# A change to a kernel

A Trainium2 kernel in raw Bass. Each change is traced through the code before it is run; then its result is given, and at the end why.

## The kernel

This version passes the check below. Parts that the changes do not touch are left out, as marked.

~~~python
from contextlib import ExitStack
import concourse.bass as bass
from concourse import mybir
ALU = mybir.AluOpType
ACT = mybir.ActivationFunctionType
AX = mybir.AxisListType
F32 = mybir.dt.float32
BF16 = mybir.dt.bfloat16
FP16 = mybir.dt.float16
I32 = mybir.dt.int32
F32R = mybir.dt.float32r
P = 128
ROUND = 1.5 * 2.0 ** 23
# ... lines 14 to 17 left out
class Count:
    def __init__(self, sem):
        self.sem, self.value = sem, 0
    def up(self, by=1):
        self.value += by
        return self.sem, by
    def now(self):
        return self.sem, self.value
def over(ap, axis, n):
    shape = list(ap.shape)
    shape.insert(axis, n)
    return ap.unsqueeze(axis).broadcast_to(shape)
# ... lines 30 to 33 left out
def build(nc, ins, out):
    N, D = ins["x"].shape
    E = ins["src"].shape[0]
    HEADS, C = ins["L0_gnn_att"].shape
    F = ins["L0_gnn_W1"].shape[1]
    LAYERS = ins["L1_gnn_W"].shape[0]
    NB = -(-N // P)
    NP = NB * P
    LAST = N - (NB - 1) * P
    KC = D // P
    FC = F // P
    EP = 125
    EJ = E // EP
    LOW = 32
    HIGH = NP // LOW
    HPB = P // LOW
    PACK = 2048
    PAIR = 2 * P
    NG = (E + NB * (PAIR - 1)) // PAIR
    NC = 2 * NG
    SG = P // HEADS
    SK = NC // SG
    RUN = SK * P
# ... lines 57 to 60 left out
    SPLITS = 2
    TW = D + HEADS
    ZRING = 2
    QUAD = 2 * PAIR
# ... lines 65 to 76 stand in the diff
        def sb(name, shape, dt=F32):
            return ctx.enter_context(nc.sbuf_tensor(name, shape, dt))
        left_table = nc.dram_tensor("left_table", (NP, TW), F32, kind="Internal").ap()
        bank = ctx.enter_context(nc.psum_tensor("bank", [P, 8, 512], F32))
# ... lines 81 to 83 left out
        iota = sb("iota", [P, max(NC, EJ)])
        minus_own = sb("minus_own", [P, 1])
        is_head = sb("is_head", [P, HEADS])
        is_run = sb("is_run", [P, SG])
# ... lines 88 to 112 left out
        SIZE = (nc.sbuf_usable_end - arena_at) // 32 * 8
        arena = sb("arena", [P, SIZE])
        class Plan:
            def __init__(self, at, end=SIZE, base=arena):
                self.at, self.end, self.base = at, end, base
            def room(self, words):
                assert self.at + words <= self.end, (self.at, words, self.end)
                self.at += words
                return self.at - words
            def take(self, *shape, dt=F32):
                size = 1
                for n in shape:
                    size *= n
                words = size if dt in (F32, I32) else -(-size // 2)
                at = self.room(words)
                ap = self.base[:, at:at + words]
                if dt is not F32:
                    ap = ap.bitcast(dt)
                if len(shape) > 1:
                    names = " ".join(f"a{i}" for i in range(len(shape)))
                    ap = ap.rearrange(f"p ({names}) -> p {names}", **{f"a{i}": n for i, n in enumerate(shape)})
                return ap
            def rounded(self, name, *shape):
                size = 1
                for n in shape:
                    size *= n
                at = self.room(size)
                t = nc.alloc_sbuf_tensor_at(name, [P, *shape], F32R, offset=arena_at + 4 * at)
                return t[(slice(None),) * (1 + len(shape))]
        W1_AT = SIZE - KC * F
# ... lines 143 to 148 left out
        src_of = plan.take(NC, dt=I32)
        src_low = plan.take(NC)
        code = plan.take(NC)
        key = plan.take(NC)
# ... lines 153 to 158 left out
        plan = Plan(0, W1_AT - EARLY)
        xr_hi, xr_lo = plan.rounded("xr_hi", NB, D), plan.rounded("xr_lo", NB, D)
        linear = plan.rounded("linear", NB, 2, HEADS)
        after_right = plan.at
        w_left = plan.take(KC, D)
        w_right = plan.take(KC, D)
        trans = [plan.take(KC, P) for _ in range(3)]
        wa = plan.take(2, KC, HEADS)
        att_linear = plan.take(D)
        tile = [plan.take(TW) for _ in range(4)]
        scratch = plan.take(NG * (NB - 1) + NG + 4 * NC)
        ranked = Plan(W1_AT).take(HIGH * EJ)
        in_counts = lambda: Plan(0, NB * NP, counts[:, :, :].rearrange("p b n -> p (b n)"))
        sort = in_counts()
        digit = sort.take(EJ, dt=BF16)
        digits = sort.take(HIGH, EJ, dt=BF16)
# ... lines 175 to 193 stand in the diff
        rows_y = [plan.take(2, D) for _ in range(2)]
        gap_t = plan.take(QUAD)
        hot_t = [plan.rounded(f"hot_t{i}", QUAD) for i in range(2)]
        score = plan.take(NC, HEADS)
        plan = in_counts()
        key_rows = plan.take(SK, P)
# ... lines 200 to 203 left out
        ends = plan.take(4 * SG)
        small = plan.take(9 * SG)
        carry_rows = plan.take(2 * SG)
# ... lines 207 to 217 left out
        hot = [plan.take(P) for _ in range(4)]
# ... lines 219 to 255 left out
        rows3 = [plan.take(D) for _ in range(2)]
        PAD_FROM = LAST // 32 * 32
        R0 = slice(0, EP)
        H8 = slice(0, HEADS)
        edge_view = lambda ap: ap.rearrange("(p j) -> p j", j=EJ)
# ... lines 261 to 263 left out
        at = 0
        for name, n in (("L0_gnn_ln1_g", KC), ("L0_gnn_ln1_b", KC), ("L0_gnn_ln2_g", KC), ("L0_gnn_ln2_b", KC),
                        ("L1_gnn_ln_g", KC * LAYERS), ("L1_gnn_ln_b", KC * LAYERS), ("L0_gnn_b1", FC)):
            vectors[name] = at
            vector_rows.append((name, at, n))
            at += n
        assert at == VECTORS
        column = lambda name, k: columns[:, vectors[name] + k:vectors[name] + k + 1]
# ... lines 272 to 278 stand in the diff
            for _ in range(steps):
                next(program, None)
        def beside(program, steps, j):
            advance(program, (j + 1) * steps // EJ - j * steps // EJ)
# ... lines 283 to 297 left out
        d_again = [sem(f"again{i}_in") for i in range(DEPTH)]
        d_w2 = [sem(f"w2_{i}_in") for i in range(len(W2_PARTS) - 1)]
        d_x2, d_layer_w, d_layer_b, d_out = sem("x_again_in"), sem("layer_w_in"), sem("layer_b_in"), sem("rows_out")
        vo, ao, to, go = count("vector_order"), count("scalar_order"), count("tensor_order"), count("gpsimd_order")
# ... lines 302 to 309 stand in the diff
        att_split, att_weighted, att_folded = count("att_split"), count("att_weighted"), count("att_folded")
        right_hi, right_split = count("right_hi"), count("right_split")
        twice_normed, biased = count("twice_normed"), count("biased")
        x_turned, trans_ready, projected, tile_ready = count("x_turned"), count("trans_ready"), count("projected"), count("tile_ready")
        slots_ready, keys_laid, keys_turned, keys_copied = count("slots_ready"), count("keys_laid"), count("keys_turned"), count("keys_copied")
        halves_ready, z_primed, local_spread, hot_t_ready = count("halves_ready"), count("z_primed"), count("local_spread"), count("hot_t_ready")
        seeded, rows_added, rows_weighted, pair_scored = count("seeded"), count("rows_added"), count("rows_weighted"), count("pair_scored")
        sources_kept, linear_added, targets_kept = count("sources_kept"), count("linear_added"), count("targets_kept")
        scores_laid, scores_turned, ends_laid, ends_summed = count("scores_laid"), count("scores_turned"), count("ends_laid"), count("ends_summed")
        carries_laid, carries_spread, shifted_down, exp_ready = count("carries_laid"), count("carries_spread"), count("shifted_down"), count("exp_ready")
        exp_turned, agg_zero, weights_ready = count("exp_turned"), count("agg_zero"), count("weights_ready")
        message, hot_ready, tile_summed, sums_added = count("message"), count("hot_ready"), count("tile_summed"), count("sums_added")
        edge_hots, pair_counted, counts_copied, counts_apart = count("edge_hots"), count("pair_counted"), count("counts_copied"), count("counts_apart")
        in_degree, den_ready, att_added, att_added_pool = count("in_degree"), count("den_ready"), count("att_added"), count("att_added_pool")
        normed, rows_turned, rows_moved, rows_hi, rows_lo, rest_added = count("normed"), count("rows_turned"), count("rows_moved"), count("rows_hi"), count("rows_lo"), count("rest_added")
# ... lines 325 to 332 left out
        def sync(s):
            s.dma_start(src_in[R0, :], edge_view(ins["src"])).then_inc(d_edges, 16)
            s.dma_start(dst_in[R0, :], edge_view(ins["dst"])).then_inc(d_edges, 16)
            s.dma_start(x_in[:, 0:NB - 1, :], ins["x"][0:(NB - 1) * P, :].rearrange("(b p) d -> p b d", p=P)).then_inc(d_x, 16)
            s.wait_ge(padded.sem, 1)
            s.dma_start(x_in[0:LAST, NB - 1, :], ins["x"][(NB - 1) * P:N, :]).then_inc(d_x, 16)
            for name, at, n in vector_rows:
                src = ins[name]
                if len(src.shape) == 2:
                    src = src.rearrange("l d -> (l d)")
                s.dma_start(columns_in[at:at + n, :], src.rearrange("(k p) -> k p", p=P)).then_inc(d_vectors, 16)
# ... lines 344 to 348 left out
            for b in range(NB):
                s.wait_ge(tile_ready.sem, 2 * b + 1)
# ... lines 351 to 357 left out
            s.wait_ge(tile_summed.sem, NC)
# ... lines 359 to 389 left out
        def gpsimd(g):
            g.memset(x_in[PAD_FROM:P, NB - 1, :], 0.0).then_inc(*padded.up())
            g.wait_ge(*padded.now())
            g.iota(digits[:, DIGITS_BY_VECTOR:LOW, :], [[1, LOW - DIGITS_BY_VECTOR], [0, EJ]], base=DIGITS_BY_VECTOR, channel_multiplier=0,
                   allow_small_or_imprecise_dtypes=True).then_inc(*digits_low.up())
# ... lines 395 to 397 left out
            g.affine_select(out=ident[:, :], in_=ident[:, :], compare_op=ALU.not_equal, fill=1.0,
                            base=0, pattern=[[-1, P]], channel_multiplier=1)
            g.affine_select(out=earlier, in_=ones[:, :], compare_op=ALU.is_ge, fill=0.0,
                            base=-1, pattern=[[1, P]], channel_multiplier=-1)
            g.iota(iota[:, :], [[1, max(NC, EJ)]], base=0, channel_multiplier=0, allow_small_or_imprecise_dtypes=True)
# ... lines 403 to 408 stand in the diff
            g.wait_ge(d_w, 32)
            g.wait_ge(att_split.sem, 1)
            for p, w in zip(products, (w_left, w_right)):
                g.tensor_tensor(p.rearrange("p (k n) -> p k n", n=D), w, over(att_linear, 1, KC), ALU.mult).then_inc(*att_weighted.up())
            g.wait_ge(d_bias, 32)
            def split_right(b):
                g.wait_ge(right_hi.sem, b + 1)
                g.tensor_tensor(xr_lo[:, b, :], tile[2 * (b % 2) + 1][:, 0:D], as_float(xr_hi[:, b, :]), ALU.subtract)
                g.tensor_tensor(linear[:, b, 1, :], tile[2 * (b % 2) + 1][:, D:TW], as_float(linear[:, b, 0, :]), ALU.subtract).then_inc(*right_split.up())
            steps_done = 0
            for b in range(NB):
                g.wait_ge(twice_normed.sem, b + 1)
                g.tensor_tensor(state[:, b, :], state[:, b, :], gat_bias, ALU.add).then_inc(*biased.up())
                if b % TWO == TWO - 1:
# ... lines 423 to 440 stand in the diff
                    g.indirect_dma_start(out=gathered[n % DEPTH][:, i, :], out_offset=None, in_=left_table,
                                         in_offset=bass.IndirectOffsetOnAxis(ap=src_of[:, c:c + 1], axis=0)).then_inc(landed[n % DEPTH], 16)
            g.wait_ge(slots_ready.sem, 1)
# ... lines 444 to 456 left out
            for b in range(GROUP, NB):
                a3 = agg[:, b, :].rearrange("p (h c) -> p h c", c=C)
                g.tensor_tensor(a3, a3, over(agg_den[:, b, 0:HEADS], 2, C), ALU.mult).then_inc(*go.up())
# ... lines 460 to 471 left out
            for b in range(NB - 1, 0, -1):
                own_columns, before = counts[:, :, b * P:(b + 1) * P], counts[:, :, (b - 1) * P:b * P]
                g.tensor_tensor(own_columns, own_columns, before, ALU.subtract).then_inc(*counts_apart.up())
# ... lines 475 to 482 left out
        def tensor(t):
            def turn(rows_ap, psum, done):
                for k in range(KC):
                    ins_ = t.transpose(bank[:, psum, k * P:(k + 1) * P], rows_ap[:, k * P:(k + 1) * P], ident[:, :])
                ins_.then_inc(*done.up())
            def projections():
# ... lines 489 to 497 left out
                for b in range(NB):
# ... lines 499 to 501 left out
                    for side, w in enumerate((w_left, w_right)):
                        t.wait_ge(trans_ready.sem, b + 1)
                        t.wait_ge(d_w, 32)
                        if b:
                            t.wait_ge(tile_ready.sem, 2 * (b - 1) + side + 1)
# ... lines 507 to 510 left out
                        t.wait_ge(att_folded.sem, 2)
                        for k in range(KC):
                            ins_ = t.matmul(bank[:, 4 + side, 0:HEADS], trans[b % 3][:, k, :], wa[:, side, k, :], start=(k == 0), stop=(k == KC - 1))
                        ins_.then_inc(*projected.up())
# ... lines 515 to 527 stand in the diff
                t.matmul(bank[R0, 6, 0:radix], ones[R0, R0], shifted[R0, 0:radix], start=True, stop=False)
                t.matmul(bank[R0, 6, 0:radix], earlier[R0, R0], per_digit[R0, 0:radix], start=False, stop=True).then_inc(*digit_starts.up())
            t.wait_ge(constants.sem, 1)
            t.wait_ge(d_vectors, 16 * len(vector_rows))
            t.transpose(bank[:, 7, 0:VECTORS], columns_in[0:VECTORS, :], ident[0:VECTORS, 0:VECTORS]).then_inc(*vectors_turned.up())
            projecting = projections()
            digit_sums(LOW)
            advance(projecting, sum(NORM_STEPS) + LOW_STEPS)
            pick(0, EP, EJ, lambda j: beside(projecting, COLUMN_STEPS, j))
            advance(projecting, HIGH_STEPS)
            digit_sums(HIGH)
            t.wait_ge(base_ready.sem, 1)
            t.wait_ge(columns_ready.sem, 1)
            t.matmul(bank[:, 7, 0:HIGH], ones[R0, :], total[R0, 0:HIGH], start=True, stop=True).then_inc(*block_sums.up())
# ... lines 542 to 547 stand in the diff
            def spread_local(m):
                if m == 0:
                    t.wait_ge(halves_ready.sem, 1)
                if m >= 2:
                    t.wait_ge(hot_t_ready.sem, m - 1)
                for q in range(QUAD // P):
                    c = QUAD // P * m + q
                    ins_ = t.matmul(bank[:, 4 + m % 2, q * P:(q + 1) * P], local_half[:, c:c + 1].broadcast_to([P, P]), ident_half, start=True, stop=True)
                ins_.then_inc(*local_spread.up())
            def add_right(n):
                at = t.value_load(block_of[0:1, n:n + 1], min_val=0, max_val=NB - 1)
                t.wait_ge(hot_t_ready.sem, n // 2 + 1)
                t.wait_ge(seeded.sem, n + 1)
                for i in range(2):
                    mine = hot_t[n // 2 % 2][:, (n % 2 * 2 + i) * P:(n % 2 * 2 + i + 1) * P]
                    for part in (xr_hi, xr_lo):
                        ins_ = t.matmul(bank[:, 2 * (n % ZRING) + i, :], mine, part[:, bass.ds(at, 1), :].rearrange("p b n -> p (b n)"),
                                        start=False, stop=(part is xr_lo), skip_group_check=True)
                ins_.then_inc(*rows_added.up())
                for i in range(2):
# ... lines 568 to 572 left out
                    ins_ = t.matmul(bank[:, 6 + c // LINEAR_TILES % 2, at_column:at_column + 2 * HEADS], mine,
                                    linear[:, bass.ds(at, 1), :, :].rearrange("p b w h -> p (b w h)"), start=True, stop=True, skip_group_check=True)
                ins_.then_inc(*linear_added.up())
# ... lines 576 to 578 left out
            t.wait_ge(tile_ready.sem, 2 * NB)
            for k in range(2 * ZRING):
                ins_ = t.matmul(bank[:, k, :], iota_node[:, 0:P], iota_node[:, 0:512], start=True, stop=True)
            ins_.then_inc(*z_primed.up())
            t.wait_ge(right_split.sem, NB)
# ... lines 584 to 588 left out
            for k in range(SK):
                ins_ = t.transpose(flat[:, k * P:(k + 1) * P], score_rows[:, k, :], ident[:, :])
            ins_.then_inc(*scores_turned.up())
            t.wait_ge(ends_laid.sem, 1)
            t.matmul(bank[H8, 6, 0:4 * SG], is_head[:, :], ends, start=True, stop=True).then_inc(*ends_summed.up())
            t.wait_ge(carries_laid.sem, 1)
            t.matmul(bank[:, 6, 128:128 + 2 * SG], to_rows[:, :], carry_rows[H8, :], start=True, stop=True).then_inc(*carries_spread.up())
            t.wait_ge(exp_ready.sem, 1)
            for k in range(SK):
                ins_ = t.transpose(flat[:, k * P:(k + 1) * P], turned[:, k * P:(k + 1) * P], ident[:, :])
            ins_.then_inc(*exp_turned.up())
            for n in range(NG):
# ... lines 601 to 607 left out
                for i in range(2):
# ... lines 609 to 613 left out
                    t.matmul(bank[:, SUMS + n % 2, 0:HEADS + 1], hot[c % 4], weights[:, c, :], start=(i == 0), stop=(i == 1)).then_inc(*tile_summed.up())
                if n:
                    t.wait_ge(counts_copied.sem, n)
                for i in range(2):
                    c = 2 * n + i
                    t.wait_ge(edge_hots.sem, c + 1)
                    for at in range(0, NP, 512):
                        end = min(NP, at + 512)
                        ins_ = t.matmul(flat[:, COUNT_AT + at:COUNT_AT + end], low_hot[c % 4], code_hot[c % 4][:, at:end],
                                        start=(c == 0), stop=(c == NC - 1), skip_group_check=True)
                    if i:
                        ins_.then_inc(*pair_counted.up())
# ... lines 626 to 646 left out
            def hidden_product(n):
# ... lines 648 to 654 left out
                for i, (a, b, k) in enumerate(terms):
                    ins_ = t.matmul(bank[:, s, 0:cols], a[:, k, :], b[:, k, 0:cols], start=(i == 0), stop=(i == len(terms) - 1))
                ins_.then_inc(*hidden_done.up())
            def output_product(n):
# ... lines 659 to 661 left out
                for q, b in enumerate(blocks_of(g0)):
                    rows = rows_in(b)
                    if f == 0 and g0:
                        t.wait_ge(output_added.sem, g0 - GROUP + q + 1)
                    for i, (a, w) in enumerate(three((hidden_hi[s], hidden_lo[s]), (w2_hi[s], w2_lo[s]))):
                        ins_ = t.matmul(bank[0:rows, 2 + q, :], a[:, q * P:q * P + rows], w, start=(f == 0 and i == 0), stop=(f == FC - 1 and i == 2))
                ins_.then_inc(*output_done.up())
# ... lines 669 to 687 left out
            def project_of(i, b):
# ... lines 689 to 694 left out
                for n, (a, w, k) in enumerate(terms):
                    ins_ = t.matmul(bank[:, 6 + s, :], a[:, k, :], w[:, k, :], start=(n == 0), stop=(n == len(terms) - 1))
                ins_.then_inc(*conv_projected.up())
# ... lines 698 to 700 left out
            def convolutions(exact):
                def aggregate(i, b, first, end):
# ... lines 703 to 708 left out
                    for s in range(first, end):
                        t.wait_ge(hw_ready.sem, i * NB + s + 1)
                        for part in (hw_hi, hw_lo):
# ... lines 712 to 714 left out
                            ins_ = t.matmul(bank[0:n, r % SUMS3, :], lhs, rhs, start=(s == 0 and part is hw_hi), stop=(s == NB - 1 and part is hw_lo))
                    if end == NB:
                        ins_.then_inc(*aggregated.up())
# ... lines 718 to 766 left out
        def scalar(a):
# ... lines 768 to 772 left out
            def move_turned(dest, psum, gain, offset):
                for k in range(KC):
                    ins_ = a.activation(dest[:, k, :], bank[:, psum, k * P:(k + 1) * P], ACT.Identity,
                                        bias=column(offset[0], offset[1] + k), scale=column(gain[0], gain[1] + k))
                return ins_
            def one_hot(out_ap, gap_ap, iota_ap, minus_ap):
                a.activation(gap_ap, iota_ap, ACT.Abs, bias=minus_ap).then_inc(*ao.up())
                a.wait_ge(*ao.now())
                return a.activation(out_ap, gap_ap, ACT.Relu, bias=ones[0:iota_ap.shape[0], 0:1], scale=-1.0)
            def projections():
# ... lines 783 to 789 left out
                for b in range(NB):
# ... lines 791 to 793 left out
                    for side in range(2):
# ... lines 795 to 800 left out
                        if b >= 2 and side == 1:
                            a.wait_ge(right_split.sem, b - 1)
                        a.activation(tile[n % 4][:, 0:D], bank[:, 2 + side, :], ACT.Copy)
                        a.activation(tile[n % 4][:, D:TW], bank[:, 4 + side, 0:HEADS], ACT.Copy).then_inc(*tile_ready.up())
                        if side:
                            a.wait_ge(*tile_ready.now())
# ... lines 807 to 821 stand in the diff
                a.activation(x_scale[:, nth, blocks], x_moments[:, nth, blocks, 1], ACT.Sqrt, bias=eps[:, :]).then_inc(*x_rooted[nth].up())
            def x_norm(nth, g):
                a.wait_ge(x_scaled[nth].sem, g + 1)
                for b in range(g * TWO, (g + 1) * TWO):
                    scale, shift = x_scale[:, nth, b:b + 1], x_shift[:, nth, b:b + 1]
                    if nth == 0:
# ... lines 828 to 833 left out
            projecting = projections()
            for t in range(NG2 + 3):
# ... lines 836 to 838 left out
                    x_norm(0, t - 1)
                if 0 <= t - 2 < NG2:
                    x_root(1, t - 2)
                if 0 <= t - 3 < NG2:
# ... lines 843 to 852 stand in the diff
                a.activation(gap_t, bank[:, 4 + m % 2, :], ACT.Abs, bias=minus_own[:, :]).then_inc(*ao.up())
                if m >= 2:
                    a.wait_ge(rows_added.sem, 2 * (m - 1))
# ... lines 856 to 859 left out
            def seed(n):
                at = 2 * (n % ZRING)
# ... lines 862 to 866 left out
                a.activation(bank[:, at:at + 2, :], gathered[n % DEPTH][:, :, 0:D], ACT.Copy).then_inc(*seeded.up())
# ... lines 868 to 882 left out
            def hot_of(c):
                if c >= 4:
                    a.wait_ge(tile_summed.sem, c - 3)
                one_hot(hot[c % 4], gap[c % 4], iota[:, 0:P], minus_local[:, c:c + 1]).then_inc(*hot_ready.up())
            def copy_counts(n):
                at = a.value_load(block_of[0:1, n:n + 1], min_val=0, max_val=NB - 1)
# ... lines 889 to 891 left out
                a.activation(counts[:, :, bass.ds(at * P, P)], flat[:, COUNT_AT:COUNT_AT + NP].rearrange("p (b n) -> p b n", n=P), ACT.Copy).then_inc(*counts_copied.up())
# ... lines 893 to 1063 left out
        def vector(v):
            def averages(rows_ap):
                k = averaged.value
                v.bn_stats(stat[:, k % SLOTS, :], rows_ap).then_inc(*vo.up())
                v.wait_ge(*vo.now())
                v.bn_aggr(moments[:, k % SLOTS, :], stat[:, k % SLOTS, :]).then_inc(*averaged.up())
                return k
            def normalise(k, out_ap, rows_ap):
                v.wait_ge(rooted.sem, k + 1)
# ... lines 1073 to 1087 stand in the diff
                s3 = by_digit(running, radix)
                v.wait_ge((digits_high if radix == HIGH else digits_low).sem, 1)
                v.wait_ge(*vo.now())
                v.tensor_tensor(by_digit(match, radix), over(digit[R0, :], 1, radix), digits[R0, 0:radix, :], ALU.is_equal).then_inc(*vo.up())
                v.wait_ge(*vo.now())
                v.tensor_tensor_scan(running[R0, 0:radix * EJ], match[R0, 0:radix * EJ], match[R0, 0:radix * EJ], 0.0, ALU.add, ALU.max).then_inc(*vo.up())
                v.memset(shifted[R0, 0:1], 0.0).then_inc(*vo.up())
                v.wait_ge(*vo.now())
                v.tensor_copy(total[R0, 0:radix], s3[:, :, EJ - 1]).then_inc(*vo.up())
                v.tensor_copy(shifted[R0, 1:radix], s3[:, 0:radix - 1, EJ - 1]).then_inc(*vo.up())
                v.wait_ge(*vo.now())
                v.tensor_tensor(per_digit[R0, 0:radix], total[R0, 0:radix], shifted[R0, 0:radix], ALU.subtract).then_inc(*digit_counts.up())
            def start_digits(radix):
                v.wait_ge(*digit_counts.now())
                v.wait_ge(digit_starts.sem, digit_counts.value)
                return v.scalar_tensor_tensor(base_of[R0, 0:radix], bank[R0, 6, 0:radix], -1.0, shifted[R0, 0:radix], ALU.add, ALU.subtract)
            def place_edges(radix, by):
                r3 = by_digit(ranked, radix)
                v.wait_ge(*vo.now())
                v.tensor_tensor(r3, by_digit(running, radix), over(base_of[R0, 0:radix], 2, EJ), ALU.add).then_inc(*vo.up())
                v.wait_ge(*vo.now())
                v.tensor_tensor(r3, r3, by_digit(match, radix), ALU.mult).then_inc(*vo.up())
                v.wait_ge(*vo.now())
                v.tensor_reduce(place[R0, :], r3.rearrange("p k j -> p j k"), AX.X, ALU.add).then_inc(*vo.up())
                if radix == HIGH:
                    v.wait_ge(constants.sem, 1)
                    v.tensor_reduce(is_head[:, :], ident[:, :].rearrange("p (g h) -> p h g", h=HEADS), AX.X, ALU.add)
                    v.tensor_reduce(is_run[:, :], ident[:, :].rearrange("p (g h) -> p g h", h=HEADS), AX.X, ALU.add)
# ... lines 1116 to 1132 stand in the diff
                        v.wait_ge(once_normed.sem, b + 1)
                    elif b == 0:
                        v.wait_ge(d_x, 32)
                    v.bn_stats(stat[:, b, :], (state if nth else x_in)[:, b, :]).then_inc(*vo.up())
                v.wait_ge(*vo.now())
                for b in range(g * TWO, (g + 1) * TWO):
                    ins_ = v.bn_aggr(x_moments[:, nth, b, :], stat[:, b, :])
                ins_.then_inc(*x_averaged[nth].up())
            def x_rows_scale(nth, g):
                blocks = slice(g * TWO, (g + 1) * TWO)
                v.wait_ge(x_rooted[nth].sem, g + 1)
                v.reciprocal(x_scale[:, nth, blocks], x_scale[:, nth, blocks]).then_inc(*vo.up())
                v.wait_ge(*vo.now())
                v.scalar_tensor_tensor(x_shift[:, nth, blocks], x_moments[:, nth, blocks, 0], -1.0, x_scale[:, nth, blocks], ALU.mult, ALU.mult).then_inc(*x_scaled[nth].up())
            def before_projections():
                v.wait_ge(d_wide, 16)
                v.tensor_scalar(att_relu, att_linear, 1.0 - SLOPE, None, ALU.mult).then_inc(*vo.up())
                v.wait_ge(*vo.now())
                v.tensor_scalar(att_linear, att_linear, SLOPE, None, ALU.mult).then_inc(*att_split.up())
# ... lines 1152 to 1164 left out
            def pad_blocks():
                v.wait_ge(block_sums.sem, 1)
                v.tensor_copy(block_end, bank[:, 7, 0:HIGH].rearrange("p (b q) -> p b q", q=HPB)[:, :, HPB - 1]).then_inc(*vo.up())
                v.memset(block_before[:, 0:1], 0.0).then_inc(*vo.up())
                v.wait_ge(*vo.now())
                v.tensor_copy(block_before[:, 1:NB], block_end[:, 0:NB - 1]).then_inc(*vo.up())
                v.wait_ge(*vo.now())
                v.tensor_tensor(block_n, block_end, block_before, ALU.subtract).then_inc(*vo.up())
# ... lines 1173 to 1179 stand in the diff
                v.tensor_tensor(pair_at, pair_end, pairs, ALU.subtract).then_inc(*vo.up())
                v.wait_ge(*vo.now())
                v.scalar_tensor_tensor(shift, pair_at, float(PAIR), block_before, ALU.mult, ALU.subtract).then_inc(*vo.up())
                v.wait_ge(*vo.now())
                b3 = base_of[R0, 0:HIGH].rearrange("p (b q) -> p b q", q=HPB)
                v.tensor_tensor(b3, b3, over(shift[R0, :], 2, HPB), ALU.add).then_inc(*vo.up())
                p3 = passed.rearrange("p (g b) -> p g b", b=NB - 1)
                v.tensor_tensor(p3, over(pair_at[:, 1:NB], 1, NG), over(iota[:, 0:NG], 2, NB - 1), ALU.is_le).then_inc(*vo.up())
                v.wait_ge(*vo.now())
                v.tensor_reduce(block_f, p3, AX.X, ALU.add).then_inc(*vo.up())
                v.wait_ge(*vo.now())
                v.tensor_copy(block_of[:, :], block_f[0:1, :]).then_inc(*vo.up())
# ... lines 1192 to 1231 stand in the diff
            v.scalar_tensor_tensor(local[:, :].rearrange("p (g i) -> p g i", i=2), over(block_f, 2, 2), -float(P),
                                   key[:, :].rearrange("p (g i) -> p g i", i=2), ALU.mult, ALU.add).then_inc(*vo.up())
            v.wait_ge(*vo.now())
            v.tensor_scalar(local[:, :], local[:, :], -1.0, None, ALU.add).then_inc(*vo.up())
            v.wait_ge(*vo.now())
            v.tensor_copy(local_half, local[:, :]).then_inc(*halves_ready.up())
            v.tensor_scalar(minus_local, local, -1.0, None, ALU.mult).then_inc(*vo.up())
            v.scalar_tensor_tensor(code[:, :], code[:, :], float(P), local[:, :], ALU.mult, ALU.add).then_inc(*slots_ready.up())
            v.wait_ge(*slots_ready.now())
            v.tensor_copy(key_rows.rearrange("p k (g h) -> p k g h", h=HEADS), over(key.rearrange("p (g k) -> p k g", k=SK), 3, HEADS)).then_inc(*keys_laid.up())
# ... lines 1242 to 1247 left out
            v.tensor_scalar(reset[:, 1:RUN], reset[:, 1:RUN], FAR, None, ALU.mult).then_inc(*vo.up())
            first_of_run, last_of_run = turned_key[:, 0:1], turned_key[:, RUN - 1:RUN]
            v.tensor_scalar(not_first, turned_key, first_of_run, FAR, ALU.not_equal, ALU.mult).then_inc(*vo.up())
            v.tensor_scalar(not_last, turned_key, last_of_run, FAR, ALU.not_equal, ALU.mult).then_inc(*vo.up())
# ... lines 1252 to 1257 left out
            for n in range(NG):
                at, y = 2 * (n % ZRING), rows_y[n % 2]
                sc = score[:, 2 * n:2 * n + 2, :].rearrange("p i h -> p (i h)")
                v.wait_ge(rows_added.sem, n + 1)
                v.scalar_tensor_tensor(y, bank[:, at:at + 2, :], 0.0, over(att_relu, 1, 2), ALU.max, ALU.mult).then_inc(*rows_weighted.up())
# ... lines 1263 to 1269 left out
            v.wait_ge(targets_kept.sem, -(-NC // LINEAR_TILES))
# ... lines 1271 to 1274 left out
            v.tensor_copy(score_rows.rearrange("p k (g h) -> p k g h", h=HEADS), score.rearrange("p (g k) h -> p k g h", k=SK)).then_inc(*scores_laid.up())
# ... lines 1276 to 1288 left out
            v.tensor_copy(small[H8, 0:4 * SG], bank[H8, 6, 0:4 * SG]).then_inc(*vo.up())
            v.memset(small[H8, 4 * SG:7 * SG], 0.0).then_inc(*vo.up())
            v.memset(carry_rows[H8, :], FAR).then_inc(*vo.up())
            v.wait_ge(*vo.now())
            for dest, one, other in ((wall[:, 1:SG], last_key[:, 1:SG], last_key[:, 0:SG - 1]),
# ... lines 1294 to 1297 left out
                v.tensor_scalar(dest, dest, FAR, None, ALU.mult).then_inc(*vo.up())
# ... lines 1299 to 1302 left out
            v.tensor_tensor(carry_f[:, 1:SG], chain_f[:, 0:SG - 1], over_f[:, 1:SG], ALU.add).then_inc(*vo.up())
            v.tensor_tensor(carry_b[:, 0:SG - 1], chain_b[:, 1:SG], over_f[:, 1:SG], ALU.add).then_inc(*carries_laid.up())
            c3 = ends[:, 0:2 * SG].rearrange("p (w g) -> p w g", w=2)
            v.wait_ge(carries_spread.sem, 1)
            v.tensor_tensor(c3, bank[:, 6, 128:128 + 2 * SG].rearrange("p (w g) -> p w g", w=2), over(is_run[:, :], 1, 2), ALU.mult).then_inc(*vo.up())
# ... lines 1308 to 1315 left out
            v.tensor_tensor(turned, turned, ahead_max, ALU.subtract).then_inc(*shifted_down.up())
# ... lines 1317 to 1320 left out
            v.tensor_copy(weights[:, :, 0:HEADS].rearrange("p (g k) h -> p k g h", k=SK),
                          flat[:, 0:RUN].rearrange("p (k g h) -> p k g h", g=SG, h=HEADS)).then_inc(*weights_ready.up())
            v.wait_ge(*weights_ready.now())
            def add_sums(n):
                s0 = n % SUMS
                at = block_number(n)
# ... lines 1327 to 1335 left out
            for n in range(NG):
# ... lines 1337 to 1340 left out
                v.tensor_tensor(w.rearrange("p i (h c) -> p i h c", c=C), gathered[s][:, :, 0:D].rearrange("p i (h c) -> p i h c", c=C),
                                over(weights[:, 2 * n:2 * n + 2, 0:HEADS], 3, C), ALU.mult).then_inc(*message.up())
                for c in (2 * n, 2 * n + 1):
# ... lines 1344 to 1346 left out
                    v.tensor_scalar(code_hot[c % 4], iota_node, code[:, c:c + 1], None, ALU.is_equal).then_inc(*edge_hots.up())
# ... lines 1348 to 1393 left out
            def degree_steps():
# ... lines 1395 to 1398 left out
                for b in range(NB):
                    ins_ = v.tensor_reduce(most[:, b:b + 1], counts[:, b, :], AX.X, ALU.max)
# ... lines 1401 to 1430 left out
            def add_output(g0):
                for q, b in enumerate(blocks_of(g0)):
                    rows = rows_in(b)
# ... lines 1434 to 1503 left out
            first = []
# ... lines 1505 to 1589 left out
~~~

## The check

Each version is built for the chip and then run in the instruction-level simulator with its race detector on. The run must end, and the outputs must be finite and agree with the reference within bounds. A version can fail by a data race, a semaphore race, a deadlock, NaN or inf, wrong values, a read of memory that it has not written, or a refusal by the build. The simulator fills memory that was never written with NaN and refuses most reads of bytes that still belong to an earlier tile.

## Change 1, to the kernel above

~~~diff
--- before.py
+++ after.py
@@ -65,12 +65,13 @@
     LINEAR_TILES = 512 // (2 * HEADS)
     COUNT_AT = 5 * 512
     W1_PARTS = 2 * KC
-    RING = 8
+    BATCH, QUARTET = 16, 4
+    BATCHES = EJ // BATCH
     VECTORS = KC * (4 + 2 * LAYERS) + FC
     TWO = 2
     NG2 = NB // TWO
     DIGITS_BY_VECTOR = LOW // 2
-    assert NB == 10 and E == EP * EJ and N < PACK and SG * SK == NC and NP % LOW == 0
+    assert NB == 10 and E == EP * EJ and EJ % BATCH == 0 and N <= 2048 and N < PACK and SG * SK == NC and NP % LOW == 0
     with ExitStack() as ctx:
         sem = lambda n: ctx.enter_context(nc.semaphore(n))
         count = lambda n: Count(sem(n))
@@ -175,19 +176,20 @@
         match = sort.take(HIGH * EJ, dt=BF16)
         running = sort.take(HIGH * EJ, dt=BF16)
         src_in, dst_in, digit_i = sort.take(EJ, dt=I32), sort.take(EJ, dt=I32), sort.take(EJ, dt=I32)
-        src_g, dst_g, packed, place, place_hi, place_lo, minus_row = [sort.take(EJ) for _ in range(7)]
+        place, quotient = sort.take(EJ), sort.take(EJ)
+        place_hi, place_lo, src_half, dst_half = [sort.take(EJ, dt=FP16) for _ in range(4)]
+        iota_four = sort.take(max(NC, EJ), QUARTET, dt=FP16)
         total, shifted, per_digit, base_of = [sort.take(HIGH) for _ in range(4)]
         block_end, block_before, block_n, pairs, pair_end, pair_at, shift = [sort.take(NB) for _ in range(7)]
         columns_in = sort.take(P)
         x_moments, x_scale, x_shift = sort.take(2, NB, 2), sort.take(2, NB), sort.take(2, NB)
-        rings = Plan(0, HIGH * EJ, ranked)
-        pick_row = [rings.take(P) for _ in range(RING)]
-        pick_col = [rings.take(max(NC, EJ)) for _ in range(RING)]
-        pick_gap = [rings.take(P) for _ in range(RING)]
+        rings = Plan(W1_AT)
+        pick_dst, pick_src = [[rings.take(BATCH // QUARTET, P, QUARTET, dt=FP16) for _ in range(n)] for n in (3, 2)]
+        pick_col = [rings.take(BATCH // QUARTET, max(NC, EJ), QUARTET, dt=FP16) for _ in range(2)]
         products = [ranked[:, side * KC * D:(side + 1) * KC * D] for side in range(2)]
         late = Plan(0, NG * (NB - 1) + NG + 4 * NC, scratch)
         passed, block_f = late.take(NG * (NB - 1)), late.take(NG)
-        slots_i, part_i, high_i, low_i = [late.take(NC, dt=I32) for _ in range(4)]
+        high_i, low_i = [late.take(NC, dt=I32) for _ in range(2)]
         plan = Plan(after_right, W1_AT - EARLY)
         gathered = [plan.take(2, TW) for _ in range(DEPTH)]
         agg_at = plan.at
@@ -272,7 +274,7 @@
         rows_in = lambda b: min(P, N - b * P)
         STEPS = NB + NB * 2 * KC
         NORM_STEPS = [2, 4, 6, 6, 6]
-        LOW_STEPS, COLUMN_STEPS, HIGH_STEPS = 20, 6, 12
+        LOW_STEPS, COLUMN_STEPS, HIGH_STEPS = 20, 10, 12
         PLACE_STEPS = STEPS - sum(NORM_STEPS) - LOW_STEPS - COLUMN_STEPS - HIGH_STEPS
         SPLIT_FIRST = (sum(NORM_STEPS) + LOW_STEPS - 1) // (2 * KC + 1)
         def advance(program, steps):
@@ -302,8 +304,7 @@
         padded, constants, digits_low, digits_high = count("pad_zero"), count("constants"), count("digits_low"), count("digits_high")
         vectors_turned, columns_ready = count("vectors_turned"), count("columns_ready")
         digit_counts, digit_starts, base_ready, block_sums = count("digit_counts"), count("digit_starts"), count("base_ready"), count("block_sums")
-        placed, negated = count("placed"), count("negated")
-        hot_by_scalar, hot_by_pool, hot_columns, picked = count("hot_by_scalar"), count("hot_by_pool"), count("hot_columns"), count("picked")
+        hot_once, hot_columns, hot_src, batch_hot, picked = count("hot_once"), count("hot_columns"), count("hot_src"), count("batch_hot"), count("picked")
         x_averaged, x_rooted, x_scaled = ([count(f"{name}_{nth}") for nth in ("first", "second")] for name in ("x_averaged", "x_rooted", "x_scaled"))
         once_normed = count("once_normed")
         averaged, rooted = count("averaged"), count("rooted")
@@ -403,6 +404,7 @@
             g.memset(eps[:, :], LN_EPS)
             g.memset(zero[:, :], 0.0)
             g.iota(minus_own[:, :], [[0, 1]], base=0, channel_multiplier=-1, allow_small_or_imprecise_dtypes=True)
+            g.iota(iota_four, [[1, max(NC, EJ)], [0, QUARTET]], base=0, channel_multiplier=0, allow_small_or_imprecise_dtypes=True)
             g.iota(iota_node, [[1, NP]], base=0, channel_multiplier=0, allow_small_or_imprecise_dtypes=True).then_inc(*constants.up())
             g.iota(digits[:, LOW:HIGH, :], [[1, HIGH - LOW], [0, EJ]], base=LOW, channel_multiplier=0,
                    allow_small_or_imprecise_dtypes=True).then_inc(*digits_high.up())
@@ -423,18 +425,8 @@
                     steps_done += NORM_STEPS[b // TWO]
                 while right_split.value < (steps_done - 1) // (2 * KC + 1):
                     split_right(right_split.value)
-            def hot_rows(nth, out_rows, row):
-                g.wait_ge(placed.sem, nth + 1)
-                for j in range(1, EJ, 3):
-                    if j >= RING:
-                        g.wait_ge(picked.sem, nth * EJ + j - RING + 1)
-                    g.tensor_scalar(pick_row[j % RING][R0, 0:out_rows], iota[R0, 0:out_rows], row[R0, j:j + 1], None, ALU.is_equal).then_inc(*hot_by_pool.up())
-            while right_split.value < SPLIT_FIRST:
-                split_right(right_split.value)
-            hot_rows(0, EP, place_hi)
             while right_split.value < NB:
                 split_right(right_split.value)
-            hot_rows(1, P, place_lo)
             def gather(landed, n):
                 for i in range(2):
                     c = 2 * n + i
@@ -515,13 +507,14 @@
                         yield
             def pick(nth, out_rows, width, between):
                 for j in range(EJ):
-                    i = j % RING
-                    if j % 3 == 0:
-                        t.wait_ge(hot_by_scalar.sem, nth * ((EJ + 2) // 3) + j // 3 + 1)
-                    if j % 3 == 1:
-                        t.wait_ge(hot_by_pool.sem, nth * ((EJ + 1) // 3) + j // 3 + 1)
-                    t.wait_ge(hot_columns.sem, nth * EJ + j + 1)
-                    t.matmul(bank[0:out_rows, 6, 0:width], pick_row[i][R0, 0:out_rows], pick_col[i][R0, 0:width], start=(j == 0), stop=(j == EJ - 1)).then_inc(*picked.up())
+                    n, at = nth * BATCHES + j // BATCH, (j % BATCH // QUARTET, j % QUARTET)
+                    if j % BATCH == 0:
+                        t.wait_ge(batch_hot.sem, n + 1)
+                    for psum, rows in ((6, pick_dst[n % 3]), (7, pick_src[n % 2])):
+                        ins_ = t.matmul(bank[0:out_rows, psum, 0:width], rows[R0, at[0], 0:out_rows, at[1]], pick_col[n % 2][R0, at[0], 0:width, at[1]],
+                                        start=(j == 0), stop=(j == EJ - 1))
+                    if j % BATCH == BATCH - 1:
+                        ins_.then_inc(*picked.up())
                     between(j)
             def digit_sums(radix):
                 t.wait_ge(digit_counts.sem, 1 + (radix == HIGH))
@@ -542,6 +535,7 @@
             advance(projecting, PLACE_STEPS)
             pick(1, P, NC, lambda j: None)
             t.wait_ge(keys_laid.sem, 1)
+            t.wait_ge(tile_ready.sem, 2 * NB)
             for k in range(SK):
                 ins_ = t.transpose(flat[:, k * P:(k + 1) * P], key_rows[:, k, :], ident[:, :])
             ins_.then_inc(*keys_turned.up())
@@ -807,15 +801,6 @@
                             a.activation(xr_hi[:, b, :], tile[n % 4][:, 0:D], ACT.Copy)
                             a.activation(linear[:, b, 0, :], tile[n % 4][:, D:TW], ACT.Copy).then_inc(*right_hi.up())
                         yield
-            def hot_rows(nth, out_rows, row, between):
-                for j in range(EJ):
-                    if j % 3 == 0:
-                        i = j % RING
-                        a.wait_ge(negated.sem, nth + 1)
-                        if j >= RING:
-                            a.wait_ge(picked.sem, nth * EJ + j - RING + 1)
-                        one_hot(pick_row[i][R0, 0:out_rows], pick_gap[i][R0, 0:out_rows], iota[R0, 0:out_rows], minus_row[R0, j:j + 1]).then_inc(*hot_by_scalar.up())
-                    between(j)
             def x_root(nth, g):
                 blocks = slice(g * TWO, (g + 1) * TWO)
                 a.wait_ge(x_averaged[nth].sem, g + 1)
@@ -843,10 +828,6 @@
                     x_norm(1, t - 3)
                     advance(projecting, NORM_STEPS[t - 3])
             advance(projecting, LOW_STEPS)
-            hot_rows(0, EP, place_hi, lambda j: beside(projecting, COLUMN_STEPS, j))
-            advance(projecting, HIGH_STEPS)
-            advance(projecting, PLACE_STEPS)
-            hot_rows(1, P, place_lo, lambda j: None)
             advance(projecting, STEPS)
             def target_hots(m):
                 a.wait_ge(local_spread.sem, m + 1)
@@ -1073,15 +1054,10 @@
                 v.reciprocal(rstd[:, k % SLOTS, :], deviation[:, k % SLOTS, :]).then_inc(*vo.up())
                 v.wait_ge(*vo.now())
                 return v.tensor_scalar(out_ap, rows_ap, moments[:, k % SLOTS, 0:1], rstd[:, k % SLOTS, :], ALU.subtract, ALU.mult)
-            def divide(quotient, value, by, remainder):
-                v.tensor_scalar(quotient, value, 1.0 / by, -(by - 1) / 2.0 / by, ALU.mult, ALU.add).then_inc(*vo.up())
-                v.wait_ge(*vo.now())
-                ins_ = v.tensor_scalar(quotient, quotient, ROUND, ROUND, ALU.add, ALU.subtract)
-                if remainder is None:
-                    return ins_
-                ins_.then_inc(*vo.up())
-                v.wait_ge(*vo.now())
-                return v.scalar_tensor_tensor(remainder, quotient, -float(by), value, ALU.mult, ALU.add)
+            def divide(result, raw, value, by):
+                v.tensor_scalar(raw, value, 1.0 / by, -(by - 1) / 2.0 / by, ALU.mult, ALU.add).then_inc(*vo.up())
+                v.wait_ge(*vo.now())
+                return v.tensor_scalar(result, raw, ROUND, ROUND, ALU.add, ALU.subtract)
             def by_digit(ap, radix):
                 return ap[R0, 0:radix * EJ].rearrange("p (k j) -> p k j", j=EJ)
             def count_digits(radix):
@@ -1116,17 +1092,30 @@
                     v.tensor_copy(ident_half, ident[:, :]).then_inc(*vo.up())
                     v.tensor_copy(to_rows[:, :].rearrange("q (g h) -> q g h", h=HEADS), over(ident[0:HEADS, 0:HEADS], 1, SG))
                 v.wait_ge(*vo.now())
-                divide(place_hi[R0, :], place[R0, :], by, place_lo[R0, :]).then_inc(*placed.up())
-            def hot_cols(nth, out_rows, width, row, col):
-                v.wait_ge(*placed.now())
-                v.tensor_scalar(minus_row[R0, :], row[R0, :], -1.0, None, ALU.mult).then_inc(*negated.up())
-                for j in range(EJ):
-                    i = j % RING
-                    if j >= RING:
-                        v.wait_ge(picked.sem, nth * EJ + j - RING + 1)
-                    if j % 3 == 2:
-                        v.tensor_scalar(pick_row[i][R0, 0:out_rows], iota[R0, 0:out_rows], row[R0, j:j + 1], None, ALU.is_equal)
-                    v.tensor_scalar(pick_col[i][R0, 0:width], iota[R0, 0:width], col[R0, j:j + 1], packed[R0, j:j + 1], ALU.is_equal, ALU.mult).then_inc(*hot_columns.up())
+                divide(place_hi[R0, :], quotient[R0, :], place[R0, :], by).then_inc(*vo.up())
+                v.wait_ge(*vo.now())
+                v.scalar_tensor_tensor(place_lo[R0, :], place_hi[R0, :], -float(by), place[R0, :], ALU.mult, ALU.add).then_inc(*vo.up())
+            def hot_batches(nth, out_rows, width, row, col):
+                by_four = lambda ap, n, m: over(ap[R0, n % BATCHES * BATCH:(n % BATCHES + 1) * BATCH].rearrange("p (g q) -> p g q", q=QUARTET), 2, m)
+                numbers = lambda m: over(iota_four[R0, 0:m, :], 1, BATCH // QUARTET)
+                v.wait_ge(*vo.now())
+                v.wait_ge(constants.sem, 1)
+                first, end = nth * BATCHES, (nth + 1) * BATCHES
+                for n in range(first, end + 1):
+                    if n < end:
+                        if n >= 3:
+                            v.wait_ge(picked.sem, n - 2)
+                        v.tensor_tensor(pick_dst[n % 3][R0, :, 0:out_rows, :], numbers(out_rows), by_four(row, n, out_rows), ALU.is_equal).then_inc(*hot_once.up())
+                    if n > first:
+                        hot = pick_dst[(n - 1) % 3][R0, :, 0:out_rows, :]
+                        v.wait_ge(hot_src.sem, n)
+                        v.tensor_tensor(hot, hot, by_four(dst_half, n - 1, out_rows), ALU.mult).then_inc(*batch_hot.up())
+                    if n < end:
+                        if n >= 2:
+                            v.wait_ge(picked.sem, n - 1)
+                        v.tensor_tensor(pick_col[n % 2][R0, :, 0:width, :], numbers(width), by_four(col, n, width), ALU.is_equal).then_inc(*hot_columns.up())
+                        v.wait_ge(hot_once.sem, n + 1)
+                        v.tensor_tensor(pick_src[n % 2][R0, :, 0:out_rows, :], pick_dst[n % 3][R0, :, 0:out_rows, :], by_four(src_half, n, out_rows), ALU.mult).then_inc(*hot_src.up())
             def x_average(nth, g):
                 for b in range(g * TWO, (g + 1) * TWO):
                     if nth:
@@ -1173,7 +1162,7 @@
                 v.wait_ge(*vo.now())
                 v.tensor_scalar(block_n, block_n, 1.0, float(PAIR - 1), ALU.max, ALU.add).then_inc(*vo.up())
                 v.wait_ge(*vo.now())
-                divide(pairs, block_n, PAIR, None).then_inc(*vo.up())
+                divide(pairs, pairs, block_n, PAIR).then_inc(*vo.up())
                 v.wait_ge(*vo.now())
                 v.tensor_tensor_scan(pair_end, pairs, pairs, 0.0, ALU.add, ALU.max).then_inc(*vo.up())
                 v.wait_ge(*vo.now())
@@ -1192,40 +1181,35 @@
             for k in range(DIGITS_BY_VECTOR):
                 v.memset(digits[:, k, :], float(k)).then_inc(*vo.up())
             v.wait_ge(d_edges, 32)
-            v.tensor_copy(src_g[R0, :], src_in[R0, :]).then_inc(*vo.up())
-            v.tensor_copy(dst_g[R0, :], dst_in[R0, :]).then_inc(*vo.up())
             v.tensor_scalar(digit_i[R0, :], dst_in[R0, :], LOW - 1, None, ALU.bitwise_and).then_inc(*vo.up())
-            v.wait_ge(*vo.now())
-            v.scalar_tensor_tensor(packed[R0, :], dst_g[R0, :], float(PACK), src_g[R0, :], ALU.mult, ALU.add).then_inc(*vo.up())
+            v.tensor_copy(src_half[R0, :], src_in[R0, :]).then_inc(*vo.up())
+            v.tensor_copy(dst_half[R0, :], dst_in[R0, :]).then_inc(*vo.up())
+            v.wait_ge(*vo.now())
             v.tensor_copy(digit[R0, :], digit_i[R0, :]).then_inc(*vo.up())
             count_digits(LOW)
             before_projections()
             start_digits(LOW).then_inc(*vo.up())
             place_edges(LOW, EJ)
-            hot_cols(0, EP, EJ, place_hi, place_lo)
-            v.wait_ge(picked.sem, EJ)
-            v.tensor_copy(packed[R0, :], bank[R0, 6, 0:EJ]).then_inc(*vo.up())
-            v.wait_ge(*vo.now())
-            v.tensor_copy(digit_i[R0, :], packed[R0, :]).then_inc(*vo.up())
-            v.wait_ge(*vo.now())
-            v.tensor_scalar(digit_i[R0, :], digit_i[R0, :], (PACK * LOW).bit_length() - 1, None, ALU.arith_shift_right).then_inc(*vo.up())
+            hot_batches(0, EP, EJ, place_hi, place_lo)
+            v.wait_ge(picked.sem, BATCHES)
+            v.tensor_copy(digit_i[R0, :], bank[R0, 6, 0:EJ]).then_inc(*vo.up())
+            v.tensor_scalar(dst_half[R0, :], bank[R0, 6, 0:EJ], 1.0, None, ALU.add).then_inc(*vo.up())
+            v.wait_ge(*vo.now())
+            v.tensor_scalar(digit_i[R0, :], digit_i[R0, :], LOW.bit_length() - 1, None, ALU.arith_shift_right).then_inc(*vo.up())
+            v.tensor_copy(src_half[R0, :], bank[R0, 7, 0:EJ]).then_inc(*vo.up())
             v.wait_ge(*vo.now())
             v.tensor_copy(digit[R0, :], digit_i[R0, :]).then_inc(*vo.up())
-            v.tensor_scalar(packed[R0, :], packed[R0, :], float(PACK), None, ALU.add).then_inc(*vo.up())
             count_digits(HIGH)
             start_digits(HIGH).then_inc(*base_ready.up())
             pad_blocks()
             place_edges(HIGH, P)
-            hot_cols(1, P, NC, place_lo, place_hi)
-            v.wait_ge(picked.sem, 2 * EJ)
-            v.tensor_copy(slots_i, bank[:, 6, 0:NC]).then_inc(*vo.up())
-            v.wait_ge(*vo.now())
-            v.tensor_scalar(src_of[:, :], slots_i, PACK - 1, None, ALU.bitwise_and).then_inc(*vo.up())
-            v.tensor_scalar(part_i, slots_i, PACK.bit_length() - 1, None, ALU.arith_shift_right).then_inc(*vo.up())
+            hot_batches(1, P, NC, place_lo, place_hi)
+            v.wait_ge(picked.sem, 2 * BATCHES)
+            v.tensor_copy(src_of[:, :], bank[:, 7, 0:NC]).then_inc(*vo.up())
+            v.tensor_copy(key[:, :], bank[:, 6, 0:NC]).then_inc(*vo.up())
             v.wait_ge(*vo.now())
             v.tensor_scalar(high_i, src_of[:, :], P.bit_length() - 1, None, ALU.arith_shift_right).then_inc(*vo.up())
             v.tensor_scalar(low_i, src_of[:, :], P - 1, None, ALU.bitwise_and).then_inc(*vo.up())
-            v.tensor_copy(key[:, :], part_i).then_inc(*vo.up())
             v.wait_ge(*vo.now())
             v.tensor_copy(src_low[:, :], low_i).then_inc(*vo.up())
             v.tensor_copy(code[:, :], high_i).then_inc(*vo.up())
~~~

### Trace

1. The diff, hunk by hunk.
 - Constants: `RING` goes; `BATCH, QUARTET = 16, 4` and `BATCHES` come; new asserts on EJ and N.
 - Sort plan: f32 `src_g`, `dst_g`, `packed`, `minus_row` go. `quotient`, fp16 `place_hi/place_lo/src_half/dst_half` and `iota_four` come.
 - Rings: `Plan(W1_AT)` holds 3 `pick_dst`, 2 `pick_src`, 2 `pick_col`, all fp16. `slots_i` and `part_i` go.
 - COLUMN_STEPS goes from 6 to 10; the semaphores become `hot_once, hot_columns, hot_src, batch_hot, picked`.
 - gpsimd: an iota of `iota_four`; `hot_rows` is removed.
 - tensor: `pick` writes banks 6 and 7 and counts batches; a new `tile_ready` wait precedes the key transposes.
 - scalar: `hot_rows` is removed.
 - vector: `divide` is reshaped, `hot_batches` replaces `hot_cols`, and unpacking reads banks 6 and 7.

2. Sizes. The shape values are not printed. E = 20000 is a consistent trial: EJ=160, NG=(20000+2550)//256=88, NC=176, and with HEADS=8, SG=16, SK=11. BATCHES=10. NB=10 and D=512 give KC=4.

3. Space in the sort plan. Old: seven f32 rows, 1120 words. New: 320 + 4·80 + 176·4/2 = 992 words. It shrinks, so `in_counts` still holds it.

4. Space in the rings. A hot tile is 4·128·4 halves = 1024 words; five make 5120. `pick_col` is 4·176·4 halves = 1408 words; two make 2816. The total is 7936 words against KC·F. `ranked` alone took 6400 from the same base, so KC·F is at least that; with F=2048 it is 8192. The margin is 256 words, 1 KiB. F is not printed, but the 6400 words exclude F=1024. In this trial it fits; the real F stays unseen.

5. Aliasing: do the rings collide with `ranked`? `place_edges` writes and reduces `ranked`, and `hot_batches` starts with `v.wait_ge(*vo.now())`. The second `place_edges` comes after `v.wait_ge(picked.sem, BATCHES)`, so all round-one matmuls have finished reading. `products` were already overwritten by `ranked` in the old order. The W1 load's wait is left out; `picked` is not among its edited lines.

6. Hot batch rotation, by hand.
 - n=0: `pick_dst[0]`, hot_once=1; `pick_col[0]`; wait hot_once≥1; `pick_src[0]`, hot_src=1.
 - n=1: `pick_dst[1]`; then wait hot_src≥1, `pick_dst[0]` multiplied in place, batch_hot=1; then col[1], src[1].
 - n=2: `pick_dst[2]`, batch_hot=2, then `picked`≥1 frees col[0] and src[0].
 - n=3: `picked`≥1 means batch 0 is done and `pick_dst[0]` is free; later `picked`≥2.
 - n=9: waits 7 and 8. n=10 (end): batch_hot=10 only.
 - Round two, n=10: `picked`≥8, slot 1, last used by batch 7.
 - Last, n=20: batch_hot=20.
 The slot reuse is exact.

7. Can that loop deadlock? `picked`≥n-1 in trip n needs batch n-2, whose `batch_hot` n-1 was issued in trip n-1. Tensor's `t.wait_ge(batch_hot.sem, n + 1)` needs only vector, and vector needs only earlier batches. No cycle arises here.

8. `hot_columns` is never waited on. Does tensor see `pick_col` complete? Its write precedes `pick_src` and the multiply that raises `batch_hot` on the same engine. The Trainium skill describes the VectorE queue as strict FIFO, with a pipeline drain before the next op starts. Both later ops also sit behind waits on vector increments issued after it or around it. So `batch_hot` covers `pick_col`. The read-after-write pairs that matter (`pick_dst` into `pick_src`, and the in-place product) each have `hot_once` or `hot_src` waits.

9. Operand legality. The `numbers` view is [125,4,m,4], and `by_four` is [125,4,m,4] with a zero step on m; three free dims, as the printed message `tensor_tensor` has. `iota_four` is an fp16 iota made before `constants.up()`, and vector waits on `constants`. Matmul operands step 4 halves, both fp16, M≤128, width ≤176 in one bank.

10. Numbers. dst ≤ N-1, and dst+1 ≤ 2048 is exact in fp16 by the new assert. Each output slot gets at most one product, so the sums are exact. `place_hi` ≤ 176 and `place_lo` < 160. ROUND add and subtract run in fp32 inside VectorE, then cast to fp16; the f32 `quotient` feeds them. Empty slots give key 0 and src 0, as the old packing did. The shift is now 5 instead of 16, since the dst value is no longer times 2048.

11. Bank 7. The first user is the `VECTORS` transpose. Before `pick(0)`, tensor advances 44 projection steps, which wait on `trans_ready`. `move_turned` takes its gain and offset from `columns`; the projection call itself is left out, but `trans_ready` would follow that read. The column copy, on either scalar or vector, would then precede the `pick(0)` matmuls. Next, `src_half` is copied out before `base_ready`, which gates `block_sums`. `pad_blocks` reads bank 7 before `batch_hot` 11. Final reads wait on `picked` 20, raised by the bank 7 matmul, issued last; matmuls complete in order.

12. Bank 6. `start_digits` reads it before the first multiply of each round. `digit_sums(HIGH)` waits on `digit_counts` 2, which follows both bank 6 copies.

13. Waits lost with scalar `hot_rows`. `picked` used to imply that scalar had emptied the projection banks. Key transposes write flat 0:1408, banks 0 to 2, and bank 2 is read by the tile copy. The new `t.wait_ge(tile_ready.sem, 2 * NB)` closes that. Banks 4 and 5 for `spread_local` come later on tensor. Scalar can reach 20: it needs `right_split` up to 8, and gpsimd now runs its splits without interruption.

14. Waits lost with gpsimd `hot_rows`. `gathered` overlays `trans` and `tile`. Does anything order scalar's last tile use? gpsimd does `split_right` for all NB, each waiting on `right_hi` b+1, raised after the tile copies. Weight reads by tensor end before pick(1), hence before `slots_ready`. The DMA waits for the left table stand in omitted lines.

15. Vector writing `key_rows` over `x_scale` and `x_shift`: scalar's norms precede the projections that tensor finished before pick(1), and `picked` 20 orders vector. `iota_four` has only vector readers.

16. Projection steps: 24+20+10+12+24=90, equal to STEPS, so tensor finishes before pick(1).

17. Weighing: no fault follows from the printed lines. The riskiest new access is the key transpose over bank 2 without scalar's old coupling, closed by the `tile_ready` wait; next is the ring space near the end of the arena. The forecast is that the version will pass.

Verdict before the run: it passes the check (chance of passing: 84 in 100).

### Result

The version passed the check. It also gave the right result on a Trainium2 chip.

## Why change 1 passed

A near version failed with a data race:

~~~text
RaceCondition: Single-core race (core 0)
WRITE(arena) without proper synchronization with prior op READ(arena) which is DVE instruction #101, but this WRITE is only synchronized with DVE instructions through #98.
Prior Instruction I-247 : DVE TensorTensor out=[dt.float16@arena_set+57344:[[67584, 125], [512, 4], [1, 500]]] in=[dt.float16@arena_set+51200:[[67584, 125], [512, 4], [1, 500]], dt.float16@counts_set+21280:[[25600, 125], [4, 4], [0, 125], [1, 4]]] op=AluOpType.mult  update:S[batch_hot]++1
[cut]
~~~

From that version to this one (the hunks that bear on the fault; one other is left out):

~~~diff
--- before.py
+++ after.py
@@ -185,6 +185,5 @@
         x_moments, x_scale, x_shift = sort.take(2, NB, 2), sort.take(2, NB), sort.take(2, NB)
         rings = Plan(W1_AT)
-        pick_hot = rings.take(BATCH // QUARTET, P, QUARTET, dt=FP16)
-        pick_dst, pick_src = [[rings.take(BATCH // QUARTET, P, QUARTET, dt=FP16) for _ in range(2)] for _ in range(2)]
+        pick_dst, pick_src = [[rings.take(BATCH // QUARTET, P, QUARTET, dt=FP16) for _ in range(n)] for n in (3, 2)]
         pick_col = [rings.take(BATCH // QUARTET, max(NC, EJ), QUARTET, dt=FP16) for _ in range(2)]
         products = [ranked[:, side * KC * D:(side + 1) * KC * D] for side in range(2)]
@@ -306,5 +305,5 @@
         vectors_turned, columns_ready = count("vectors_turned"), count("columns_ready")
         digit_counts, digit_starts, base_ready, block_sums = count("digit_counts"), count("digit_starts"), count("base_ready"), count("block_sums")
-        hot_once, batch_hot, picked = count("hot_once"), count("batch_hot"), count("picked")
+        hot_once, hot_columns, hot_src, batch_hot, picked = count("hot_once"), count("hot_columns"), count("hot_src"), count("batch_hot"), count("picked")
         x_averaged, x_rooted, x_scaled = ([count(f"{name}_{nth}") for nth in ("first", "second")] for name in ("x_averaged", "x_rooted", "x_scaled"))
         once_normed = count("once_normed")
@@ -512,6 +511,6 @@
                     if j % BATCH == 0:
                         t.wait_ge(batch_hot.sem, n + 1)
-                    for psum, rows in ((6, pick_dst), (7, pick_src)):
-                        ins_ = t.matmul(bank[0:out_rows, psum, 0:width], rows[n % 2][R0, at[0], 0:out_rows, at[1]], pick_col[n % 2][R0, at[0], 0:width, at[1]],
+                    for psum, rows in ((6, pick_dst[n % 3]), (7, pick_src[n % 2])):
+                        ins_ = t.matmul(bank[0:out_rows, psum, 0:width], rows[R0, at[0], 0:out_rows, at[1]], pick_col[n % 2][R0, at[0], 0:width, at[1]],
                                         start=(j == 0), stop=(j == EJ - 1))
                     if j % BATCH == BATCH - 1:
@@ -1101,13 +1101,20 @@
                 v.wait_ge(*vo.now())
                 v.wait_ge(constants.sem, 1)
-                for n in range(nth * BATCHES, (nth + 1) * BATCHES):
-                    hot, dst, src = pick_hot[R0, :, 0:out_rows, :], pick_dst[n % 2][R0, :, 0:out_rows, :], pick_src[n % 2][R0, :, 0:out_rows, :]
-                    v.tensor_tensor(hot, numbers(out_rows), by_four(row, n, out_rows), ALU.is_equal).then_inc(*hot_once.up())
-                    if n >= 2:
-                        v.wait_ge(picked.sem, n - 1)
-                    v.tensor_tensor(pick_col[n % 2][R0, :, 0:width, :], numbers(width), by_four(col, n, width), ALU.is_equal)
-                    v.wait_ge(*hot_once.now())
-                    v.tensor_tensor(dst, hot, by_four(dst_half, n, out_rows), ALU.mult)
-                    v.tensor_tensor(src, hot, by_four(src_half, n, out_rows), ALU.mult).then_inc(*batch_hot.up())
+                first, end = nth * BATCHES, (nth + 1) * BATCHES
+                for n in range(first, end + 1):
+                    if n < end:
+                        if n >= 3:
+                            v.wait_ge(picked.sem, n - 2)
+                        v.tensor_tensor(pick_dst[n % 3][R0, :, 0:out_rows, :], numbers(out_rows), by_four(row, n, out_rows), ALU.is_equal).then_inc(*hot_once.up())
+                    if n > first:
+                        hot = pick_dst[(n - 1) % 3][R0, :, 0:out_rows, :]
+                        v.wait_ge(hot_src.sem, n)
+                        v.tensor_tensor(hot, hot, by_four(dst_half, n - 1, out_rows), ALU.mult).then_inc(*batch_hot.up())
+                    if n < end:
+                        if n >= 2:
+                            v.wait_ge(picked.sem, n - 1)
+                        v.tensor_tensor(pick_col[n % 2][R0, :, 0:width, :], numbers(width), by_four(col, n, width), ALU.is_equal).then_inc(*hot_columns.up())
+                        v.wait_ge(hot_once.sem, n + 1)
+                        v.tensor_tensor(pick_src[n % 2][R0, :, 0:out_rows, :], pick_dst[n % 3][R0, :, 0:out_rows, :], by_four(src_half, n, out_rows), ALU.mult).then_inc(*hot_src.up())
             def x_average(nth, g):
                 for b in range(g * TWO, (g + 1) * TWO):
~~~

The easiest place to break is the reuse of the one-hot tile by consecutive vector instructions. The near version had one `pick_hot`. Its `src` product read that tile and raised `batch_hot`, and nothing waited for it before the next trip's `is_equal` overwrote `pick_hot`.

The message prints the read: instruction #101, input at 51200, output at 57344, `update:S[batch_hot]++1`. With tiles of 2048 halves from 51200, that output is `pick_src[0]` and the input is `pick_hot`. The write is likely the next `is_equal`, as the message does not print it. "Only synchronized through #98" fits `v.wait_ge(*hot_once.now())`.

Here the next `is_equal` goes to another of three `pick_dst` slots. The in-place product that overwrites the tile waits first: `v.wait_ge(hot_src.sem, n)`, which means `pick_src` of batch n-1 has finished reading. A slot returns only after `v.wait_ge(picked.sem, n - 2)`, when the matmuls of batch n-3 are done.

The rule comes from the message: a VectorE write over bytes that an earlier VectorE instruction reads needs a wait or an explicit drain that covers that read.

The trace in hindsight. The forecast was right. Step 6 decided it; its slots and counts recount correctly.

Step 8 is false in "with a pipeline drain before the next op starts": the Trainium skill's VectorE page says a next op that is not held starts earlier, and that the drain is no data-visibility fence. `pick_col` is covered because the product that raises `batch_hot` is issued after it on the same engine. The `pick_src` op waits on `hot_once`, raised by an op issued before `pick_col`, so "both later ops" is wrong too. Step 8 also lists `hot_src` only among "read-after-write pairs"; it mainly guards an overwrite after a read, the near version's fault.

Step 15 names the wrong overlay: `key_rows` takes the first 1408 words of the counts region, over `digit` and `digits`, while `x_scale` and `x_shift` lie past word 11000.

The message supports EJ in step 2 and the ring space of step 4; it does not show HEADS or D. Offset 21280 halves is 66.5·EJ words, so EJ=160. The arena row has 33792 words and the rings start at 25600, leaving 8192 for 7936.

Steps 5, 11, 13, 14 and 15 leaned on left-out lines; the pass settles them for the checker, and the chip result was right.

To carry over. When a vector loop shares a scratch tile between trips, list every reader of the tile, on the same engine too, and find the wait that covers the last one before each overwrite, an in-place one included.
